# A change to a kernel

A Trainium2 kernel in raw Bass. Each change is traced through the code before it is run; then its result is given, and at the end why.

## The inputs

From the reference program:

~~~python
kernel_name = 'mk_decoder_preln_d1_seqx_r4_75b89a'
~~~

The reference program's inputs, by name, type and shape:

~~~text
x: float32 [4, 512, 512]
ctx_1024: float32 [4, 512, 256]
L0_attn_Wq: float32 [512, 2048]
L0_attn_Wk: float32 [512, 128]
L0_attn_Wv: float32 [512, 128]
L0_attn_Wo: float32 [2048, 512]
L0_xattn_in_proj_w: float32 [512, 256]
L0_xattn_conv_w: float32 [512, 1, 4]
L0_xattn_conv_b: float32 [512]
L0_xattn_x_proj_w: float32 [48, 512]
L0_xattn_dt_proj_w: float32 [512, 16]
L0_xattn_dt_proj_b: float32 [512]
L0_xattn_A_log: float32 [512, 16]
L0_xattn_D: float32 [512]
L0_ffn_gate_w: float32 [32, 512]
L0_ffn_gate_bias: float32 [32]
L0_ffn_fc1_w: float32 [256, 512]
L0_ffn_fc2_w: float32 [512, 256]
L0_ffn_w1: float32 [32, 256, 256]
L0_ffn_w2: float32 [32, 256, 256]
L0_ffn_shared_up_w: float32 [1024, 512]
L0_ffn_shared_down_w: float32 [512, 1024]
~~~

## The kernel

This version passes the check below. Parts that the changes do not touch are left out, as marked.

~~~python
from contextlib import ExitStack
import concourse.bass as bass
from concourse import mybir
F32 = mybir.dt.float32
F32R = mybir.dt.float32r
ACT = mybir.ActivationFunctionType
ALU = mybir.AluOpType
AX_X = mybir.AxisListType.X
P = 128
T = 512
HI, LO = 0, 1
XK_KHI, XK_KLO, XK_ROWS = 8, 9, 10
DT, DTU, Y0 = 0, 1, 2
EPS = 1e-5
class Dims:
    def __init__(self, x, ctx_in, wq, wk, in_proj, xproj, dtproj, a_log, w1):
        self.B, _, self.D = x.shape
        self.C = ctx_in.shape[2]
        self.HD = wk.shape[1]
        self.H = wq.shape[1] // self.HD
        self.KT = self.D // P
        self.CT = self.C // P
        self.ST = T // P
        self.R = dtproj.shape[1]
        self.N = a_log.shape[1]
        self.E, self.I, self.L = w1.shape
def split_matmul(pe, out, lhs_hi, lhs_lo, rhs_hi, rhs_lo, start, stop):
    pe.matmul(out, lhs_hi, rhs_hi, start=start, stop=False)
    pe.matmul(out, lhs_hi, rhs_lo, start=False, stop=False)
    return pe.matmul(out, lhs_lo, rhs_hi, start=False, stop=stop)
def split_matmuls(pe, out, lhs, rhs):
    n = len(lhs)
# ... lines 33 to 38 stand in the diff
        dve.bn_stats(stats[:, s], src[:, s]).then_inc(chain, 1)
    for s in range(tiles):
        dve.wait_ge(chain, n0 + s + 1)
        dve.bn_aggr(mv[:, s], stats[:, s]).then_inc(chain, 1)
    n = n0 + 2 * tiles
    dve.wait_ge(chain, n)
    dve.tensor_scalar(sc[:, 0], mv[:, :, 1], EPS, None, ALU.add).then_inc(var_ok, 1)
    dve.wait_ge(std_ok, std_count)
    dve.reciprocal(sc[:, 2], sc[:, 1]).then_inc(chain, 1)
    dve.wait_ge(chain, n + 1)
    dve.tensor_tensor(sc[:, 3], sc[:, 0], sc[:, 2], ALU.mult).then_inc(chain, 1)
    dve.wait_ge(chain, n + 2)
    dve.tensor_tensor(sc[:, 4], sc[:, 1], sc[:, 3], ALU.add).then_inc(chain, 1)
    dve.wait_ge(chain, n + 3)
    dve.tensor_scalar(sc[:, 3], sc[:, 4], 0.5, None, ALU.mult).then_inc(chain, 1)
    dve.wait_ge(chain, n + 4)
    dve.reciprocal(sc[:, 5], sc[:, 3]).then_inc(chain, 1)
    dve.wait_ge(chain, n + 5)
# ... lines 57 to 63 stand in the diff
        ps = lambda n: ctx.enter_context(nc.psum_tensor(n, [P, T], F32))
        ident = g.ident
        wraw = sb("wraw", [P, KT, HD * 2])
        wk_sp = sb("wk_sp", [P, 2, KT, HD], F32R)
        wv_sp = sb("wv_sp", [P, 2, KT, HD], F32R)
        wi_nat = sb("wi_nat", [P, KT, dm.C])
        wi_t = sb("wi_t", [P, CT, dm.D])
        xp_nat = sb("xp_nat", [R + 2 * N, dm.D])
        xp_t = sb("xp_t", [P, KT, R + 2 * N])
        dp_nat = sb("dp_nat", [P, KT, R])
        dp_t = sb("dp_t", [R, dm.D])
        cw = sb("cw", [P, KT, 4])
        cb = sb("cb", [P, KT])
        db = sb("db", [P, KT])
        dsk = sb("dsk", [P, KT])
        alog = sb("alog", [P, KT, N])
# ... lines 80 to 85 stand in the diff
        mv = sb("mv", [P, ST, 2])
        sc = sb("sc", [P, 6, ST])
        xk = sb("xk", [P, XK_ROWS, T], F32R)
# ... lines 89 to 93 left out
        acc = sb("acc", [P, KT, T])
# ... lines 95 to 100 left out
        mam = sb("mam", [P, 3, KT, T])
        tpx = [ps("tpx0"), ps("tpx1")]
        cps, kps, vps, mps = ps("cps"), ps("kps"), ps("vps"), ps("mps")
# ... lines 104 to 116 stand in the diff
            sp.sem_inc(xk_st, 16)
            sp.sem_inc(v_st, 16)
            sp.sem_inc(mam_st, 16)
            sp.sem_inc(bc_st, 32)
            sp.sem_inc(wq_st, 32)
            sp.dma_start(x_nat[:], x[0].rearrange("(s p) f -> p s f", p=P)).then_inc(x_in, 16)
            sp.dma_start(c_nat[:], ctx_in[0].rearrange("(s p) f -> p s f", p=P)).then_inc(c_in, 16)
            for dst, src in ((wi_nat[:], in_proj.rearrange("(k p) c -> p k c", p=P)), (xp_nat[:], xproj),
                             (dp_nat[:], dtproj.rearrange("(k p) r -> p k r", p=P)),
                             (wraw[:, :, 0:HD], Wk.rearrange("(k p) d -> p k d", p=P)),
                             (wraw[:, :, HD:2 * HD], Wv.rearrange("(k p) d -> p k d", p=P)),
                             (cw[:], conv_w.rearrange("(k p) o j -> p k (o j)", p=P)),
                             (cb[:], conv_b.rearrange("(k p) -> p k", p=P)),
                             (db[:], dt_b.rearrange("(k p) -> p k", p=P)),
# ... lines 131 to 137 stand in the diff
                sp.wait_ge(wq_h, b + 1)
# ... lines 139 to 144 stand in the diff
                sp.wait_ge(k_lo, b + 2)
                sp.dma_start(scr.xk[b], xk[:].bitcast(F32)).then_inc(xk_st, 16)
                sp.wait_ge(xd_ok, b + 1)
                for two in range(2):
                    sp.dma_start(bc_v[b, two], xdbl[R + two * N:R + (two + 1) * N, :]).then_inc(bc_st, 16)
                sp.wait_ge(dtu_ok, b + 2)
                sp.wait_ge(y0_ok, b * 4 + 4)
                sp.dma_start(scr.mam[b], mam[:]).then_inc(mam_st, 16)
            for b in range(B - 1):
                weights(b)
                sp.wait_ge(xn_ok, b * 4 + 4)
                sp.dma_start(x_nat[:], x[b + 1].rearrange("(s p) f -> p s f", p=P)).then_inc(x_in, 16)
                sp.wait_ge(c_ps, b * 2 + 2)
                sp.dma_start(c_nat[:], ctx_in[b + 1].rearrange("(s p) f -> p s f", p=P)).then_inc(c_in, 16)
                stores(b)
# ... lines 160 to 165 stand in the diff
            sp.wait_ge(bc_st, 32 * B + 32)
        @block.gpsimd
        def _(pool):
            pool.sem_inc(cor_ok, 1)
            pool.sem_inc(dt_ok, 1)
            pool.sem_inc(dtu_ok, 1)
            pool.memset(ident[:], 0.0).then_inc(ident0, 1)
            pool.memset(x_pad[:, :, 0:3], 0.0).then_inc(zpad, 1)
            pool.wait_ge(ident0, 1)
            pool.affine_select(out=ident[:], in_=ident[:], compare_op=ALU.not_equal, fill=1.0, base=0,
                               pattern=[[-1, P]], channel_multiplier=1).then_inc(ident1, 1)
# ... lines 177 to 182 stand in the diff
                pool.wait_ge(cor_ok, b + 2)
                pool.wait_ge(mam_st, b * 16 + 16)
                pool.tensor_tensor(mam[:, DT], vraw[:], ew[:], ALU.add).then_inc(dt_ok, 1)
                pool.wait_ge(dt_ok, b + 2)
                pool.wait_ge(u_ok, b * 4 + 4 + 4)
                pool.tensor_tensor(mam[:, DTU], mam[:, DT], u[:], ALU.mult).then_inc(dtu_ok, 1)
        @block.scalar
        def _(act):
# ... lines 191 to 195 left out
            act.copy(wi_t[:, 0], tpx[0][:]).then_inc(w_sb, 1)
            act.wait_ge(w_tp, 2)
            act.copy(wi_t[:, 1], tpx[1][:]).then_inc(w_sb, 1)
            act.wait_ge(w_tp, 3)
            act.copy(xp_t[:], cps[:, 0:KT * (R + 2 * N)]).then_inc(w_sb, 1)
            act.wait_ge(w_tp, 4)
            act.copy(dp_t[:], kps[0:R, :]).then_inc(w_sb, 1)
# ... lines 203 to 208 stand in the diff
                    if k == 0:
                        act.wait_ge(xk_st, b * 16 + 16)
                    act.wait_ge(tpx_ps, b * 4 + k + 1 + 4)
                    act.copy(xk[:, k], tpx[k % 2][:]).then_inc(xk_hi, 1)
                for k in range(CT):
                    act.wait_ge(c_ps, b * 2 + k + 1)
                    act.copy(c_t[:, k], cps[:]).then_inc(ct_ok, 1)
                for e in range(KT):
                    act.wait_ge(x_ps, b * 4 + e + 1)
                    act.wait_ge(conv, b * 16 + 13 + e)
                    act.copy(x_pad[:, e, 3:3 + T], xps[e % 2][:]).then_inc(xpad_ok, 1)
                act.wait_ge(k_ps, b + 1)
                act.copy(xk[:, XK_KHI], kps[:]).then_inc(k_hi, 1)
                act.wait_ge(v_ps, b * 2 + 1)
                act.copy(v_t[:], vps[:]).then_inc(v_sb, 1)
                act.wait_ge(v_ps, b * 2 + 2)
                act.wait_ge(v_st, b * 16 + 16)
                act.copy(v_nat[:], vps[:]).then_inc(v_sb, 1)
                for e in range(KT):
                    if e == 0:
                        act.wait_ge(m_ps, b * 5 + 1)
                        act.wait_ge(dtu_ok, b + 1)
                    act.wait_ge(conv, b * 16 + 12 + e + 1 + 16)
                    act.activation(u[:, e], acc[:, e], ACT.Silu).then_inc(u_ok, 1)
                act.wait_ge(m_ps, b * 5 + 1 + 5)
                act.wait_ge(bc_st, b * 32 + 32)
                act.copy(xdbl[:], mps[0:R + 2 * N, :]).then_inc(xd_ok, 1)
                act.wait_ge(av, b + 1)
                act.activation(ea[:], ea[:], ACT.Exp).then_inc(e_ok, 1)
                act.wait_ge(e_ok, b + 1)
                act.wait_ge(r_ok, b + 1)
                act.activation(el[:], ea[:], ACT.Ln, bias=1.0).then_inc(l_ok, 1)
                act.wait_ge(mam_st, b * 16 + 16)
# ... lines 242 to 304 left out
        def _(pe):
# ... lines 306 to 322 left out
            with pe.Fori(0, B) as b:
# ... lines 324 to 346 left out
                split_matmuls(pe, kps[:], [(wk_sp[:, HI, k], wk_sp[:, LO, k]) for k in range(KT)], rhs).then_inc(k_ps, 1)
                pe.wait_ge(v_sb, b * 2 + 1)
                split_matmuls(pe, vps[:], [(wv_sp[:, HI, k], wv_sp[:, LO, k]) for k in range(KT)], rhs).then_inc(v_ps, 1)
# ... lines 350 to 354 left out
                pe.wait_ge(dv, b * 4 + 1)
# ... lines 356 to 358 left out
                pe.wait_ge(xd_ok, b + 1)
                for e in range(KT):
# ... lines 361 to 728 stand in the diff
    with ExitStack() as ctx:
        sb = lambda n, s, d=F32: ctx.enter_context(nc.sbuf_tensor(n, s, d))
        ident = g.ident
        up_n = sb("up_n", [P, SJ, dm.D])
        dn_n = sb("dn_n", [P, KT, S])
        f1_n = sb("f1_n", [P, LT, dm.D])
        f2_n = sb("f2_n", [P, KT, L])
        gt_n = sb("gt_n", [E, dm.D])
        wps = [ctx.enter_context(nc.psum_tensor(f"wps{i}", [P, T], F32)) for i in range(4)]
        gt_in, f1_in, f2_in, up_in, dn_in, w_ps, w_hi, w_lo = [
            ctx.enter_context(nc.semaphore("w_" + n)) for n in "gt_in f1_in f2_in up_in dn_in w_ps w_hi w_lo".split()]
# ... lines 740 to 781 left out
def gate_route_shared(nc, dm, g, gate_bias, scr):
    B, KT, ST, E, L, S = dm.B, dm.KT, dm.ST, dm.E, dm.L, dm.S
    LT, SJ = L // P, S // P
    G, TOPG, TOPK, ROUTED = 4, 2, 8, 2.5
# ... lines 786 to 788 left out
        sb = lambda n, s, d=F32: ctx.enter_context(nc.sbuf_tensor(n, s, d))
# ... lines 790 to 1030 left out
def routed_experts(nc, dm, g, w1, w2, scr):
    E, I, L, B = dm.E, dm.I, dm.L, dm.B
# ... lines 1033 to 1037 left out
    with ExitStack() as ctx:
        sb = lambda n, s, d=F32: ctx.enter_context(nc.sbuf_tensor(n, s, d))
# ... lines 1040 to 1045 left out
        rc = sb("rc", [P, 2, T])
# ... lines 1047 to 1052 left out
        (wt_ps, w_hi, w_lo, z_ps, r_ok, c_ok, h_ok, hh_ok, hl_ok, y_ps, ye_hi, ye_lo) = [
            ctx.enter_context(nc.semaphore("e_" + n)) for n in names]
# ... lines 1055 to 1183 left out
def routed_output(nc, dm, g, scr, out):
    B, ST, LT = dm.B, dm.ST, dm.L // P
    with ExitStack() as ctx:
        part = ctx.enter_context(nc.sbuf_tensor("part", [P, B, ST, T], F32))
        ops = [ctx.enter_context(nc.psum_tensor(f"o{i}", [P, T], F32)) for i in range(4)]
        o_ps, o_ok, o_st = [ctx.enter_context(nc.semaphore("o_" + n)) for n in "ps ok st".split()]
        p_in = [ctx.enter_context(nc.semaphore(f"o_in{b}")) for b in range(B)]
        block = ctx.enter_context(nc.Block())
        @block.sync
        def _(sp):
            for b in range(B):
                sp.dma_start(part[:, b], scr.part[b]).then_inc(p_in[b], 16)
            for b in range(B):
                sp.wait_ge(o_ok, (b + 1) * ST)
                sp.dma_start(out[b].rearrange("(s p) f -> p s f", p=P), part[:, b]).then_inc(o_st, 16)
            sp.wait_ge(o_st, 16 * B)
        @block.tensor
        def _(pe):
            for n in range(B * ST):
# ... lines 1203 to 1205 left out
                split_matmuls(pe, ops[n % 4][:], [(g.yl[:, HI, l, c], g.yl[:, LO, l, c]) for l in range(LT)],
                              [(g.fc2_t[:, HI, l], g.fc2_t[:, LO, l]) for l in range(LT)]).then_inc(o_ps, 1)
        @block.vector
        def _(dve):
            for n in range(B * ST):
# ... lines 1211 to 1214 left out
                dve.tensor_tensor(part[:, b, s], part[:, b, s], ops[n % 4][:], ALU.add).then_inc(o_ok, 1)
class Held:
    pass
class Scratch:
    pass
def program(nc, a, out):
    dm = Dims(a["x"], a["ctx_1024"], a["L0_attn_Wq"], a["L0_attn_Wk"], a["L0_xattn_in_proj_w"], a["L0_xattn_x_proj_w"],
              a["L0_xattn_dt_proj_w"], a["L0_xattn_A_log"], a["L0_ffn_w1"])
    dm.S = a["L0_ffn_shared_up_w"].shape[0]
# ... lines 1224 to 1229 stand in the diff
    scr.bc = dram("bc", [dm.B, dm.N, 2, T])
    scr.x1 = dram("x1", [dm.B, P, dm.ST, dm.D])
    scr.part = dram("part", [dm.B, P, dm.ST, dm.D])
    scr.cw = dram("cw", [dm.E, dm.B * T])
    scr.y = dram("y", [dm.B, P, dm.KT, T])
    with ExitStack() as ctx:
        g = Held()
# ... lines 1237 to 1245 stand in the diff
        with ExitStack() as shared:
            held = lambda n, s: shared.enter_context(nc.sbuf_tensor(n, s, F32R))
# ... lines 1248 to 1250 left out
            g.dn_t = held("dn_t", [P, 2, dm.S // P, dm.D])
# ... lines 1252 to 1254 left out
        g.yl = ctx.enter_context(nc.sbuf_tensor("yl", [P, 2, dm.L // P, dm.B * T], F32R))
# ... lines 1256 to 1274 left out
~~~

## The check

Each version is built for the chip and then run in the instruction-level simulator with its race detector on. The run must end, and the outputs must be finite and agree with the reference within bounds. A version can fail by a data race, a semaphore race, a deadlock, NaN or inf, wrong values, a read of memory that it has not written, or a refusal by the build. The simulator fills memory that was never written with NaN and refuses most reads of bytes that still belong to an earlier tile.

## Change 1, to the kernel above

~~~diff
--- before.py
+++ after.py
@@ -33,6 +33,9 @@
     for k in range(n):
         last = split_matmul(pe, out, *lhs[k], *rhs[k], k == 0, k == n - 1)
     return last
+def free_semaphores(nc, sems):
+    nc.clear_and_free_semaphores(sems)
+    nc.all_engine_barrier()
 def layer_norm(dve, chain, n0, src, dst, stats, mv, sc, var_ok, std_ok, std_count, done):
     tiles = src.shape[1]
     for s in range(tiles):
@@ -57,7 +60,7 @@
     for s in range(tiles):
         done(dve.tensor_scalar(dst[:, s], src[:, s], mv[:, s, 0:1], sc[:, 5, s:s + 1], ALU.subtract, ALU.mult))
     return n + 5
-def prepare(nc, dm, g, x, ctx_in, Wq, Wk, Wv, in_proj, conv_w, conv_b, xproj, dtproj, dt_b, a_log, d_skip, scr):
+def prepare(nc, dm, g, x, ctx_in, Wq, Wk, Wv, Wo, in_proj, conv_w, conv_b, xproj, dtproj, dt_b, a_log, d_skip, scr):
     B, KT, ST, CT, N, R, H, HD = dm.B, dm.KT, dm.ST, dm.CT, dm.N, dm.R, dm.H, dm.HD
     with ExitStack() as ctx:
         sb = lambda n, s, d=F32: ctx.enter_context(nc.sbuf_tensor(n, s, d))
@@ -80,6 +83,8 @@
         wq_in = sb("wq_in", [P, H * HD])
         wq_hi = sb("wq_hi", [P, H * HD], F32R)
         wq_lo = sb("wq_lo", [P, H * HD], F32R)
+        wo_in = sb("wo_in", [P, H // B, dm.D])
+        wo_sp = sb("wo_sp", [P, H // B, 2, dm.D], F32R)
         x_nat = sb("x_nat", [P, ST, T])
         xn = sb("xn", [P, ST, T])
         stats = sb("stats", [P, ST, 6])
@@ -104,13 +109,15 @@
         xps = [ps("xps0"), ps("xps1")]
         names = ("w_in wq_ld wq_h wq_l wq_st ident0 ident1 w_tp w_sb w_spl zpad a_ok x_in c_in xn_ok var_ok "
                  "std_ok tpx_ps xk_hi xk_lo k_ps k_hi k_lo v_ps v_sb c_ps ct_ok x_ps xpad_ok conv u_ok m_ps "
-                 "xd_ok dv av e_ok l_ok w_ok r_ok cor_ok dt_ok dtu_ok y0_ok chain xk_st v_st mam_st bc_st lmin").split()
+                 "xd_ok dv av e_ok l_ok w_ok r_ok cor_ok dt_ok dtu_ok y0_ok chain xk_st v_st mam_st bc_st lmin wo_ld wo_h wo_l wo_st").split()
         (w_in, wq_ld, wq_h, wq_l, wq_st, ident0, ident1, w_tp, w_sb, w_spl, zpad, a_ok, x_in, c_in, xn_ok, var_ok,
          std_ok, tpx_ps, xk_hi, xk_lo, k_ps, k_hi, k_lo, v_ps, v_sb, c_ps, ct_ok, x_ps, xpad_ok, conv, u_ok, m_ps,
          xd_ok, dv, av, e_ok, l_ok, w_ok, r_ok, cor_ok, dt_ok, dtu_ok, y0_ok, chain, xk_st, v_st, mam_st,
-         bc_st, lmin) = [ctx.enter_context(nc.semaphore("p_" + n)) for n in names]
+         bc_st, lmin, wo_ld, wo_h, wo_l, wo_st) = sems = [nc.alloc_semaphore("p_" + n) for n in names]
+        ctx.callback(free_semaphores, nc, sems)
         block = ctx.enter_context(nc.Block())
         bc_v = scr.bc.rearrange("b n two t -> b two n t")
+        wo_v = scr.wo.rearrange("(b h) p two f -> b p h two f", b=B)
         wq_v = scr.wq.rearrange("h p two k c -> k two p h c")
         @block.sync
         def _(sp):
@@ -131,7 +138,10 @@
                              (dsk[:], d_skip.rearrange("(k p) -> p k", p=P)),
                              (alog[:], a_log.rearrange("(k p) n -> p k n", p=P))):
                 sp.dma_start(dst, src, allow_slow_non_contiguous=True).then_inc(w_in, 16)
+            sp.sem_inc(wo_st, 16)
             def weights(b):
+                sp.wait_ge(wo_st, b * 16 + 16)
+                sp.dma_start(wo_in[:], Wo.rearrange("(b h p) f -> b p h f", p=P, b=B)[b]).then_inc(wo_ld, 16)
                 sp.wait_ge(wq_st, b * 32 + 32)
                 sp.dma_start(wq_in[:], Wq.rearrange("(k p) n -> k p n", p=P)[b]).then_inc(wq_ld, 16)
             def stores(b):
@@ -139,6 +149,8 @@
                 sp.dma_start(wq_v[b, HI], wq_hi[:].bitcast(F32).rearrange("p (h c) -> p h c", c=HD)).then_inc(wq_st, 16)
                 sp.wait_ge(wq_l, b + 1)
                 sp.dma_start(wq_v[b, LO], wq_lo[:].bitcast(F32).rearrange("p (h c) -> p h c", c=HD)).then_inc(wq_st, 16)
+                sp.wait_ge(wo_l, b + 1)
+                sp.dma_start(wo_v[b], wo_sp[:].bitcast(F32)).then_inc(wo_st, 16)
                 sp.wait_ge(v_sb, b * 2 + 3)
                 sp.dma_start(scr.v[b], v_nat[:]).then_inc(v_st, 16)
                 sp.wait_ge(xk_lo, b * 4 + 4 + 2)
@@ -160,6 +172,7 @@
             weights(B - 1)
             stores(B - 1)
             sp.wait_ge(wq_st, 32 * B + 32)
+            sp.wait_ge(wo_st, 16 * B + 16)
             sp.wait_ge(mam_st, 16 * B + 16)
             sp.wait_ge(xk_st, 16 * B + 16)
             sp.wait_ge(v_st, 16 * B + 16)
@@ -177,6 +190,8 @@
             with pool.Fori(0, B) as b:
                 pool.wait_ge(wq_h, b + 1)
                 pool.tensor_tensor(wq_lo[:], wq_in[:], wq_hi[:].bitcast(F32), ALU.subtract).then_inc(wq_l, 1)
+                pool.wait_ge(wo_h, b + 1)
+                pool.tensor_tensor(wo_sp[:, :, LO], wo_in[:], wo_sp[:, :, HI].bitcast(F32), ALU.subtract).then_inc(wo_l, 1)
                 pool.wait_ge(lmin, b + 1)
                 pool.tensor_tensor(ew[:], ea[:], ew[:], ALU.subtract).then_inc(cor_ok, 1)
                 pool.wait_ge(r_ok, b + 2)
@@ -203,6 +218,9 @@
             act.wait_ge(w_in, 160)
             act.activation(alog[:], alog[:], ACT.Exp).then_inc(a_ok, 1)
             with act.Fori(0, B) as b:
+                act.wait_ge(wo_ld, b * 16 + 16)
+                act.wait_ge(wo_st, b * 16 + 16)
+                act.copy(wo_sp[:, :, HI], wo_in[:]).then_inc(wo_h, 1)
                 act.wait_ge(var_ok, b + 1)
                 act.activation(sc[:, 1], sc[:, 0], ACT.Sqrt).then_inc(std_ok, 1)
                 for k in range(KT):
@@ -361,368 +379,355 @@
                     if e:
                         pe.wait_ge(dv, b * 4 + e + 1)
                     pe.matmul(mps[:], dp_t[:, e * P:e * P + P], xdbl[0:R, :], start=True, stop=True).then_inc(m_ps, 1)
-def attention_and_scan(nc, dm, g, x, Wo, scr):
+def attention_and_scan(nc, dm, g, x, scr):
     B, KT, ST, N, H, HD = dm.B, dm.KT, dm.ST, dm.N, dm.H, dm.HD
     GH = 4
+    STEPS = GH * ST
     TPB = H // GH
     TURNS = B * TPB
     NG = N // TPB
     PIECES = NG * KT
     SCALE = float(HD) ** -0.5
-    RING = 4
+    DA, HB, ADD_LAG = 4, 8, 4
+    T_LAG, V_LAG = 5, 6
+    OUT0 = V_LAG
+    PROJECT = {0: [(1, 0)], 1: [(1, 1)], 2: [(1, 2), (1, 3)], 5: [(2, 0), (2, 1)], 6: [(2, 2), (2, 3)],
+               10: [(3, k) for k in range(KT)], 12: [(4, 0)], 13: [(4, 1)], 14: [(4, 2), (4, 3)]}
+    Q_OUT = {3: 1, 7: 2, 11: 3, 15: 4}
+    SCANS = [1, 1, 1, 0, 0, 1, 2, 2, 2, 2, 1, 0, 1, 1, 1, 0]
+    FIRST_SCAN = [sum(SCANS[:i]) for i in range(STEPS + 1)]
     with ExitStack() as ctx:
         sb = lambda n, s, d=F32: ctx.enter_context(nc.sbuf_tensor(n, s, d))
         ps = lambda n: ctx.enter_context(nc.psum_tensor(n, [P, T], F32))
         ident = g.ident
         xk_s = sb("xk_s", [P, 2, XK_ROWS, T], F32R)
         wq_s = sb("wq_s", [P, GH, 2, KT, HD], F32R)
-        wo_s = sb("wo_s", [P, 2, GH, dm.D])
+        wo_s = sb("wo_s", [P, GH, 2, dm.D], F32R)
         v_s = sb("v_s", [P, T])
         q_s = sb("q_s", [P, 2, 2, T], F32R)
         p_s = sb("p_s", [P, 2, ST, T])
         pt_s = sb("pt_s", [P, 2, T])
-        o_s = sb("o_s", [P, GH, T])
-        xa = sb("xa", [P, 2, ST, T])
-        mam_s = sb("mam_s", [P, 2, 3, KT, T])
-        d_a = sb("d_a", [P, RING, T])
-        hb = sb("hb", [P, RING, T])
+        o_s = sb("o_s", [P, GH, 2, T], F32R)
+        xa = sb("xa", [P, ST, T])
+        mam_s = sb("mam_s", [P, 3, KT, T])
+        d_a = sb("d_a", [P, DA, T])
+        hb = sb("hb", [P, HB, T])
         bcs = sb("bcs", [P, 2, 2, T])
-        nmax = sb("nmax", [P, GH * ST])
-        rsum = sb("rsum", [P, GH * ST])
-        rinv = sb("rinv", [P, GH * ST])
+        nmax = sb("nmax", [P, STEPS])
+        rsum = sb("rsum", [P, STEPS])
+        rinv = sb("rinv", [P, STEPS])
         qps, ops = ps("qps"), ps("ops")
         sps = [ps("sps0"), ps("sps1")]
         tps = [ps("tps0"), ps("tps1")]
         ups = [ps("ups0"), ps("ups1")]
-        names = ("xk_in v_in wo_in x_in mam_in q_ps q_hi q_lo s_ps smax p_exp rc p_nrm t_ps pt_sb pv o_sb out_ps acc "
-                 "m_da m_dbu m_scan m_prod m_add x1_st y_st").split()
-        (xk_in, v_in, wo_in, x_in, mam_in, q_ps, q_hi, q_lo, s_ps, smax, p_exp, rc, p_nrm, t_ps, pt_sb, pv, o_sb,
-         out_ps, acc, m_da, m_dbu, m_scan, m_prod, m_add, x1_st, y_st) = [
+        names = ("xk_in wo_in x_in q_ps q_hi q_lo s_ps smax p_exp rc p_nrm t_ps pt_sb pv o_hi o_lo out_ps acc "
+                 "m_da m_dbu m_scan m_prod m_add x1_st").split()
+        (xk_in, wo_in, x_in, q_ps, q_hi, q_lo, s_ps, smax, p_exp, rc, p_nrm, t_ps, pt_sb, pv, o_hi, o_lo,
+         out_ps, acc, m_da, m_dbu, m_scan, m_prod, m_add, x1_st) = [
             ctx.enter_context(nc.semaphore("a_" + n)) for n in names]
-        wq_in = [ctx.enter_context(nc.semaphore(f"a_wq_in{j}")) for j in range(GH)]
-        bc_in = [ctx.enter_context(nc.semaphore(f"a_bc_in{j}")) for j in range(2)]
+        several = lambda n, m: [ctx.enter_context(nc.semaphore(f"a_{n}{j}")) for j in range(m)]
+        wq_in, bc_in, v_in = several("wq_in", GH), several("bc_in", 2), several("v_in", ST)
+        dt_in, y_in, y_st = several("dt_in", KT), several("y_in", KT), several("y_st", KT)
         block = ctx.enter_context(nc.Block())
-        PLAN = [2, 5, 3, 3, 3]
-        FIRST = [sum(PLAN[:i]) for i in range(5)]
-        def part(i):
-            return range(FIRST[i], FIRST[i] + PLAN[i])
         @block.sync
         def _(sp):
             def load_xk(b):
                 sp.dma_start(xk_s[:, b % 2].bitcast(F32), scr.xk[b]).then_inc(xk_in, 16)
             def load_wq(G):
                 sp.dma_start(wq_s[:, G % GH].bitcast(F32), scr.wq[G % H]).then_inc(wq_in[G % GH], 16)
+            def load_wo(it):
+                h0 = it % TPB * GH
+                sp.dma_start(wo_s[:].bitcast(F32), scr.wo[h0:h0 + GH].rearrange("h p two f -> p h two f"))\
+                    .then_inc(wo_in, 16)
             def load_bc(n):
                 sp.dma_start(bcs[:, n % 2], scr.bc[n // N, n % N].rearrange("(o t) c -> o t c", o=1)
                              .to_broadcast([P, 2, T])).then_inc(bc_in[n % 2], 16)
-            def load_mam(b):
-                sp.dma_start(mam_s[:, b % 2], scr.mam[b]).then_inc(mam_in, 16)
-            def load_x(b):
-                sp.dma_start(xa[:, b % 2], x[b].rearrange("(s p) f -> p s f", p=P)).then_inc(x_in, 16)
-            def load_wo(it):
-                h0 = it % TPB * GH
-                sp.dma_start(wo_s[:, it % 2], Wo[h0 * HD:(h0 + GH) * HD, :].rearrange("(h p) f -> p h f", p=P))\
-                    .then_inc(wo_in, 16)
+            def load_dt(b, k):
+                sp.dma_start(mam_s[:, DT:DTU + 1, k], scr.mam[b, :, DT:DTU + 1, k]).then_inc(dt_in[k], 16)
+            def load_y(b, k):
+                sp.dma_start(mam_s[:, Y0, k], scr.mam[b, :, Y0, k]).then_inc(y_in[k], 16)
+            def store_y(b, k):
+                sp.dma_start(scr.y[b, :, k], mam_s[:, Y0, k]).then_inc(y_st[k], 16)
+            def load_v(b, t):
+                sp.dma_start(v_s[:, t * P:t * P + P], scr.v[b, :, t * P:t * P + P]).then_inc(v_in[t], 16)
             load_wq(0)
             load_xk(0)
             load_bc(0)
-            load_mam(0)
-            for G in range(1, GH):
+            for k in range(KT):
+                load_dt(0, k)
+            load_wq(1)
+            load_bc(1)
+            for k in range(KT):
+                load_y(0, k)
+            for G in range(2, GH):
                 load_wq(G)
-            load_bc(1)
-            sp.dma_start(v_s[:], scr.v[0]).then_inc(v_in, 16)
-            load_x(0)
+            for t in range(ST):
+                load_v(0, t)
+            sp.wait_ge(q_ps, 1)
+            load_wq(GH)
+            load_wo(0)
+            sp.dma_start(xa[:], x[0].rearrange("(s p) f -> p s f", p=P)).then_inc(x_in, 16)
             for it in range(TURNS):
+                b = it // TPB
+                new = it % TPB == 0
                 for j in range(GH):
                     G = it * GH + j
+                    if new and j == 0 and b:
+                        for k in range(KT):
+                            sp.wait_ge(m_scan, it * PIECES - KT + k + 1 + DA)
+                            load_dt(b, k)
+                        for k in range(KT):
+                            sp.wait_ge(m_add, it * PIECES - KT + k + 1 + HB)
+                            store_y(b - 1, k)
+                        for k in range(KT):
+                            sp.wait_ge(y_st[k], 16 * b)
+                            load_y(b, k)
                     if 2 <= G + 1 < TURNS * NG:
                         sp.wait_ge(m_prod, G * KT)
                         load_bc(G + 1)
-                    if G + GH < B * H:
-                        sp.wait_ge(q_ps, G + 1)
-                        load_wq(G + GH)
-                    if j == 0 and it:
-                        sp.wait_ge(pv, G * ST + 2)
-                        sp.dma_start(v_s[:], scr.v[it // TPB]).then_inc(v_in, 16)
-                    b = it // TPB
-                    if j == 1:
-                        if it >= 2:
-                            sp.wait_ge(out_ps, (it - 1) * ST + 4)
-                            sp.wait_ge(wo_in, it * 16)
+                    if G + 1 + GH < B * H:
+                        sp.wait_ge(q_ps, G + 2)
+                        load_wq(G + 1 + GH)
+                    if new and j == 1:
+                        if b:
+                            for t in range(ST):
+                                sp.wait_ge(pv, it * STEPS - ST + t + 1 + 2)
+                                load_v(b, t)
+                        if b + 1 < B:
+                            if b:
+                                sp.wait_ge(s_ps, it * STEPS + 8)
+                                sp.wait_ge(xk_in, 16 * (b + 1))
+                            load_xk(b + 1)
+                    if j == 2 and it:
+                        sp.wait_ge(out_ps, it * ST + 4)
                         load_wo(it)
-                    if it % TPB == 0 and j == 1 and b + 1 < B:
-                        if b:
-                            sp.wait_ge(s_ps, it * GH * ST + 8)
-                            sp.wait_ge(xk_in, 16 * (b + 1))
-                        load_xk(b + 1)
-                    if it % TPB == 0 and j == 2 and b:
+                    if j == 3 and new and b:
                         sp.wait_ge(acc, it * ST + 2)
-                        sp.dma_start(scr.x1[b - 1], xa[:, (b - 1) % 2]).then_inc(x1_st, 16)
-                        sp.wait_ge(m_add, it * PIECES + 4)
-                        sp.dma_start(scr.y[b - 1], mam_s[:, (b - 1) % 2, Y0]).then_inc(y_st, 16)
-                    if it % TPB == 0 and j == 3 and b + 1 < B:
-                        if b:
-                            sp.wait_ge(x1_st, 16 * b)
-                            sp.wait_ge(x_in, 16 * (b + 1))
-                        load_x(b + 1)
-                        if b:
-                            sp.wait_ge(y_st, 16 * b)
-                            sp.wait_ge(mam_in, 16 * (b + 1))
-                        load_mam(b + 1)
-            sp.wait_ge(m_add, TURNS * PIECES + 4)
-            sp.dma_start(scr.y[B - 1], mam_s[:, (B - 1) % 2, Y0]).then_inc(y_st, 16)
+                        sp.dma_start(scr.x1[b - 1], xa[:]).then_inc(x1_st, 16)
+                        sp.wait_ge(x1_st, 16 * b)
+                        sp.dma_start(xa[:], x[b].rearrange("(s p) f -> p s f", p=P)).then_inc(x_in, 16)
+            for k in range(KT):
+                sp.wait_ge(m_add, TURNS * PIECES - KT + k + 1 + HB)
+                store_y(B - 1, k)
             sp.wait_ge(acc, TURNS * ST + 2)
-            sp.dma_start(scr.x1[B - 1], xa[:, (B - 1) % 2]).then_inc(x1_st, 16)
+            sp.dma_start(scr.x1[B - 1], xa[:]).then_inc(x1_st, 16)
             sp.wait_ge(x1_st, 16 * B)
-            sp.wait_ge(y_st, 16 * B)
+            for k in range(KT):
+                sp.wait_ge(y_st[k], 16 * B)
+        class Turn:
+            def __init__(self, it, g4, g16, first=False, final=False, tail=False):
+                self.it, self.g4, self.g16, self.first, self.final, self.tail = it, g4, g16, first, final, tail
+            def has(self, i):
+                return not (self.first and i < 0) and not (self.tail and i >= 0) and not (self.final and i >= STEPS)
         def turns(eng, body):
-            body(0, 0, 0, 0, 0, True, False)
-            with eng.Fori(1, TURNS) as it:
-                body(it, eng.snap(it * GH), eng.snap(it * PIECES), eng.snap(it // TPB % 2),
-                     eng.snap((it - 1) // TPB % 2), False, False)
-            body(TURNS, TURNS * GH, TURNS * PIECES, 0, (TURNS - 1) // TPB % 2, False, True)
+            body(Turn(0, 0, 0, first=True))
+            with eng.Fori(1, TURNS - 1) as it:
+                body(Turn(it, eng.snap(it * GH), eng.snap(it * STEPS)))
+            body(Turn(TURNS - 1, (TURNS - 1) * GH, (TURNS - 1) * STEPS, final=True))
+            body(Turn(TURNS, TURNS * GH, TURNS * STEPS, tail=True))
         @block.tensor
         def _(pe):
             pe.sem_inc(s_ps, 8)
             pe.sem_inc(t_ps, 8)
             pe.sem_inc(pv, 2)
             pe.sem_inc(out_ps, 4)
-            def project(it, g4, slot, j):
-                pe.wait_ge(wq_in[j], it * 16 + 16)
-                pe.wait_ge(q_lo, g4 + (j + 1))
-                if j == 0:
-                    pe.wait_ge(xk_in, it // TPB * 16 + 16)
-                split_matmuls(pe, qps[:], [(wq_s[:, j, HI, k], wq_s[:, j, LO, k]) for k in range(KT)],
-                              [(xk_s[:, slot, k], xk_s[:, slot, 4 + k]) for k in range(KT)]).then_inc(q_ps, 1)
-            def scores(g4, g16, slot, j, s):
-                i = j * ST + s
+            def project(u, slot, j, k):
+                if k == 0:
+                    pe.wait_ge(wq_in[j % GH], (u.it + j // GH) * 16 + 16)
+                    pe.wait_ge(q_lo, u.g4 + (j + 1))
+                last = split_matmul(pe, qps[:], wq_s[:, j % GH, HI, k], wq_s[:, j % GH, LO, k], xk_s[:, slot, k],
+                                    xk_s[:, slot, 4 + k], k == 0, k == KT - 1)
+                if k == KT - 1:
+                    last.then_inc(q_ps, 1)
+            def scores(u, slot, i):
+                j, s = divmod(i, ST)
                 if s == 0:
-                    pe.wait_ge(q_lo, g4 + (j + 2))
-                pe.wait_ge(p_exp, g16 + (i + 1))
+                    pe.wait_ge(q_lo, u.g4 + (j + 2))
+                pe.wait_ge(p_exp, u.g16 + (i + 1))
                 c = slice(s * P, s * P + P)
                 split_matmul(pe, sps[s % 2][:], q_s[:, j % 2, HI, c], q_s[:, j % 2, LO, c], xk_s[:, slot, XK_KHI],
                              xk_s[:, slot, XK_KLO], True, True).then_inc(s_ps, 1)
-            def transpose(g16, j, t):
-                i = j * ST + t
+            def transpose(u, i):
+                j, t = i // ST, i % ST
                 if t == 0:
-                    pe.wait_ge(p_nrm, g16 + (j * ST + ST))
-                pe.wait_ge(pt_sb, g16 + (i + 1))
+                    pe.wait_ge(p_nrm, u.g16 + (i + ST))
+                pe.wait_ge(pt_sb, u.g16 + (i + 1))
                 for s in range(ST):
                     last = pe.transpose(tps[t % 2][:, s * P:s * P + P], p_s[:, j % 2, s, t * P:t * P + P], ident[:])
                 last.then_inc(t_ps, 1)
-            def values(it, g4, g16, j, t):
-                i = j * ST + t
+            def values(u, i):
+                j, t = i // ST, i % ST
+                if j % GH == 0:
+                    pe.wait_ge(v_in[t], (u.it + j // GH) // TPB * 16 + 16)
                 if t == 0:
-                    if j == 0:
-                        pe.wait_ge(v_in, it * 16 + 16)
-                    pe.wait_ge(o_sb, g4 + (j + 1))
-                pe.wait_ge(pt_sb, g16 + (i + 3))
+                    pe.wait_ge(o_lo, u.g4 + (j + 1))
+                pe.wait_ge(pt_sb, u.g16 + (i + 3))
                 pe.matmul(ops[:], v_s[:, t * P:t * P + P], pt_s[:, t % 2], start=t == 0, stop=t == ST - 1)\
                     .then_inc(pv, 1)
-            def output(it, g4, g16, s):
+            def output(u, s):
                 if s == 0:
-                    pe.wait_ge(o_sb, g4 + 1)
-                    pe.wait_ge(wo_in, it * 16)
-                pe.wait_ge(acc, g4 + (s - ST + 1))
-                for h in range(GH):
-                    last = pe.matmul(ups[s % 2][:], o_s[:, h, s * P:s * P + P], wo_s[:, (it - 1) % 2, h],
-                                     start=h == 0, stop=h == GH - 1)
-                last.then_inc(out_ps, 1)
-            def body(it, g4, g16, slot, prev, first, last):
-                if not last:
-                    project(it, g4, slot, 0)
-                if not first:
-                    for t in range(ST):
-                        transpose(g16, -1, t)
-                        if t:
-                            values(it, g4, g16, -1, t - 1)
-                    values(it, g4, g16, -1, ST - 1)
-                if not last:
-                    project(it, g4, slot, 1)
-                for s in range(ST):
-                    if not last:
-                        scores(g4, g16, slot, 0, s)
-                    if not first:
-                        output(it, g4, g16, s)
-                if last:
-                    return
-                for j in range(1, GH):
-                    for s in range(ST):
-                        scores(g4, g16, slot, j, s)
-                        transpose(g16, j - 1, s)
-                        if s:
-                            values(it, g4, g16, j - 1, s - 1)
-                    values(it, g4, g16, j - 1, ST - 1)
-                    if j + 1 < GH:
-                        project(it, g4, slot, j + 1)
+                    pe.wait_ge(o_lo, u.g4 + 1)
+                    pe.wait_ge(wo_in, u.it * 16)
+                pe.wait_ge(acc, u.g4 + (s - ST + 1))
+                c = slice(s * P, s * P + P)
+                split_matmuls(pe, ups[s % 2][:], [(o_s[:, h, HI, c], o_s[:, h, LO, c]) for h in range(GH)],
+                              [(wo_s[:, h, HI], wo_s[:, h, LO]) for h in range(GH)]).then_inc(out_ps, 1)
+            def body(u):
+                if u.first:
+                    pe.wait_ge(xk_in, 16)
+                    for k in range(KT):
+                        project(u, 0, 0, k)
+                if not u.tail:
+                    slot = u.it // TPB % 2
+                    slot = slot if u.first or u.final else pe.snap(slot)
+                    after = (u.it + 1) // TPB % 2
+                    after = after if u.first or u.final else pe.snap(after)
+                for i in range(STEPS):
+                    if u.has(i):
+                        scores(u, slot, i)
+                    if u.has(i - T_LAG):
+                        transpose(u, i - T_LAG)
+                    for j, k in PROJECT.get(i, ()):
+                        if u.has(j * ST) and not u.tail:
+                            if j == GH and k == 0:
+                                pe.wait_ge(xk_in, (u.it + 1) // TPB * 16 + 16)
+                            project(u, after if j == GH else slot, j, k)
+                    if u.has(i - V_LAG):
+                        values(u, i - V_LAG)
+                    if not u.first and OUT0 <= i < OUT0 + ST:
+                        output(u, i - OUT0)
             turns(pe, body)
         @block.scalar
         def _(act):
             act.sem_inc(p_exp, 2)
             act.sem_inc(pt_sb, 2)
-            act.sem_inc(o_sb, 1)
-            def q_high(g4, g16, j):
-                act.wait_ge(q_ps, g4 + (j + 1))
-                act.wait_ge(s_ps, g16 + (j * ST + 4))
+            def q_high(u, j):
+                act.wait_ge(q_ps, u.g4 + (j + 1))
+                act.wait_ge(s_ps, u.g16 + (j * ST + 4))
                 act.activation(q_s[:, j % 2, HI], qps[:], ACT.Copy, scale=SCALE).then_inc(q_hi, 1)
-            def exps(g16, j, s):
-                i = j * ST + s
+            def exps(u, i):
+                j, s = divmod(i, ST)
                 if s == 0:
-                    act.wait_ge(t_ps, g16 + (j * ST + 4))
-                act.wait_ge(smax, g16 + (i + 1))
+                    act.wait_ge(t_ps, u.g16 + (i + 4))
+                act.wait_ge(smax, u.g16 + (i + 1))
                 act.activation(p_s[:, j % 2, s], sps[s % 2][:], ACT.Exp, bias=nmax[:, i:i + 1],
                                accum_out=rsum[:, i:i + 1]).then_inc(p_exp, 1)
-            def pt_out(g16, j, t):
-                i = j * ST + t
-                act.wait_ge(t_ps, g16 + (i + 1 + 8))
-                act.wait_ge(pv, g16 + (i + 1))
-                act.copy(pt_s[:, t % 2], tps[t % 2][:]).then_inc(pt_sb, 1)
-            def o_out(g4, g16, j):
-                if j == 0:
-                    act.wait_ge(out_ps, g4 + 4)
-                act.wait_ge(pv, g16 + (j * ST + ST + 2))
-                act.copy(o_s[:, j % GH], ops[:]).then_inc(o_sb, 1)
-            def decay(it, g16, slot, k):
-                if k == 0:
-                    act.wait_ge(mam_in, it // TPB * 16 + 16)
-                act.wait_ge(m_scan, g16 + (k + 1))
-                n = it % TPB * NG + k // KT
-                act.activation(d_a[:, k % RING], mam_s[:, slot, DT, k % KT], ACT.Exp,
+            def pt_out(u, i):
+                act.wait_ge(t_ps, u.g16 + (i + 1 + 8))
+                act.wait_ge(pv, u.g16 + (i + 1))
+                act.copy(pt_s[:, i % 2], tps[i % 2][:]).then_inc(pt_sb, 1)
+            def o_high(u, j):
+                act.wait_ge(out_ps, u.g4 + j // GH * ST + 4)
+                act.wait_ge(pv, u.g16 + (j * ST + ST + 2))
+                act.copy(o_s[:, j % GH, HI], ops[:]).then_inc(o_hi, 1)
+            def decay(u, k):
+                if k < KT:
+                    act.wait_ge(dt_in[k], u.it // TPB * 16 + 16)
+                act.wait_ge(m_scan, u.g16 + (k + 1))
+                n = u.it % TPB * NG + k // KT
+                act.activation(d_a[:, k % DA], mam_s[:, DT, k % KT], ACT.Exp,
                                scale=g.a_neg[:, n, k % KT:k % KT + 1]).then_inc(m_da, 1)
-            def body(it, g4, g16, slot, prev, first, last):
-                pieces = [iter(part(i)) if not last else iter(()) for i in range(5)]
-                def decays(i, n=1):
-                    for k in range(n):
-                        m = next(pieces[i], None)
-                        if m is not None:
-                            decay(it, g16, slot, m)
-                if not last:
-                    q_high(g4, g16, 0)
-                if not first:
-                    for t in range(ST):
-                        pt_out(g16, -1, t)
-                        if t % 2 == 0:
-                            decays(0)
-                    o_out(g4, g16, -1)
-                decays(0, 9)
-                if last:
-                    return
-                q_high(g4, g16, 1)
-                decays(1)
-                for s in range(ST):
-                    exps(g16, 0, s)
-                    decays(1)
-                for j in range(1, GH):
-                    for s in range(ST):
-                        pt_out(g16, j - 1, s)
-                        exps(g16, j, s)
-                        decays(1 + j)
-                    o_out(g4, g16, j - 1)
-                    if j + 1 < GH:
-                        q_high(g4, g16, j + 1)
+            def body(u):
+                if u.first:
+                    q_high(u, 0)
+                for i in range(STEPS):
+                    if i in Q_OUT and not u.tail and u.has(Q_OUT[i] * ST):
+                        q_high(u, Q_OUT[i])
+                    if i % ST == V_LAG % ST and u.has(i - V_LAG - ST):
+                        o_high(u, (i - V_LAG - ST) // ST)
+                    if not u.tail:
+                        for k in range(FIRST_SCAN[i], FIRST_SCAN[i + 1]):
+                            decay(u, k)
+                        exps(u, i)
+                    if u.has(i - T_LAG):
+                        pt_out(u, i - T_LAG)
             turns(act, body)
         @block.vector
         def _(dve):
             dve.sem_inc(q_lo, 1)
+            dve.sem_inc(o_lo, 1)
             dve.sem_inc(acc, 2)
-            dve.sem_inc(m_scan, 4)
-            def q_low(g4, j):
-                dve.wait_ge(q_hi, g4 + (j + 1))
+            dve.sem_inc(m_scan, DA)
+            def q_low(u, j):
+                dve.wait_ge(q_hi, u.g4 + (j + 1))
                 dve.scalar_tensor_tensor(q_s[:, j % 2, LO], qps[:], SCALE, q_s[:, j % 2, HI].bitcast(F32),
                                          ALU.mult, ALU.subtract).then_inc(q_lo, 1)
-            def row_max(g16, j, s):
-                i = j * ST + s
-                dve.wait_ge(s_ps, g16 + (i + 1 + 8))
-                dve.tensor_reduce(nmax[:, i:i + 1], sps[s % 2][:], axis=AX_X, op=ALU.max, negate=True).then_inc(smax, 1)
-            def normalise(g16, j, s):
-                i = j * ST + s
-                dve.wait_ge(p_exp, g16 + (i + 1 + 2))
-                dve.reciprocal(rinv[:, i:i + 1], rsum[:, i:i + 1]).then_inc(rc, 1)
-                dve.wait_ge(rc, g16 + (i + 1))
-                dve.tensor_scalar(p_s[:, j % 2, s], p_s[:, j % 2, s], rinv[:, i:i + 1], None, ALU.mult)\
-                    .then_inc(p_nrm, 1)
-            def add_out(it, g4, prev, s):
+            def row_max(u, i):
+                dve.wait_ge(s_ps, u.g16 + (i + 1 + 8))
+                dve.tensor_reduce(nmax[:, i:i + 1], sps[i % 2][:], axis=AX_X, op=ALU.max, negate=True).then_inc(smax, 1)
+            def normalise(u, i):
+                s = i % ST
+                dve.wait_ge(p_exp, u.g16 + (i + 1 + 2))
+                dve.reciprocal(rinv[:, i % STEPS:i % STEPS + 1], rsum[:, i % STEPS:i % STEPS + 1]).then_inc(rc, 1)
+                dve.wait_ge(rc, u.g16 + (i + 1))
+                dve.tensor_scalar(p_s[:, i // ST % 2, s], p_s[:, i // ST % 2, s], rinv[:, i % STEPS:i % STEPS + 1], None,
+                                  ALU.mult).then_inc(p_nrm, 1)
+            def o_low(u, j):
+                dve.wait_ge(o_hi, u.g4 + (j + 1))
+                dve.tensor_tensor(o_s[:, j % GH, LO], ops[:], o_s[:, j % GH, HI].bitcast(F32), ALU.subtract)\
+                    .then_inc(o_lo, 1)
+            def add_out(u, s):
                 if s == 0:
-                    dve.wait_ge(x_in, (it - 1) // TPB * 16 + 16)
-                dve.wait_ge(out_ps, g4 + (s + 1))
-                dve.wait_ge(acc, g4 + (s - ST + 2))
-                dve.tensor_tensor(xa[:, prev, s], ups[s % 2][:], xa[:, prev, s], ALU.add).then_inc(acc, 1)
-            def scan(g16, k):
-                dve.wait_ge(m_da, g16 + (k + 1))
-                dve.wait_ge(m_dbu, g16 + (k + 1))
-                dve.tensor_tensor_scan(hb[:, k % RING], d_a[:, k % RING], hb[:, k % RING], 0.0, ALU.mult, ALU.add)\
+                    dve.wait_ge(x_in, (u.it - 1) // TPB * 16 + 16)
+                dve.wait_ge(out_ps, u.g4 + (s + 1))
+                dve.wait_ge(acc, u.g4 + (s - ST + 2))
+                dve.tensor_tensor(xa[:, s], ups[s % 2][:], xa[:, s], ALU.add).then_inc(acc, 1)
+            def scan(u, k):
+                dve.wait_ge(m_da, u.g16 + (k + 1))
+                dve.wait_ge(m_dbu, u.g16 + (k + 1))
+                dve.tensor_tensor_scan(hb[:, k % HB], d_a[:, k % DA], hb[:, k % HB], 0.0, ALU.mult, ALU.add)\
                     .then_inc(m_scan, 1)
-            def times_c(g16, k):
-                dve.wait_ge(m_scan, g16 + (k + 1 + 4))
-                dve.tensor_tensor(hb[:, k % RING], hb[:, k % RING], bcs[:, k // KT % 2, 1], ALU.mult).then_inc(m_prod, 1)
-            def body(it, g4, g16, slot, prev, first, last):
-                pieces = [iter(part(i)) if not last else iter(()) for i in range(5)]
-                def scans(i, n=1):
-                    for k in range(n):
-                        m = next(pieces[i], None)
-                        if m is not None:
-                            scan(g16, m)
-                            if m or not first:
-                                times_c(g16, m - 1)
-                if not last:
-                    q_low(g4, 0)
-                scans(0, 9)
-                if last:
-                    times_c(g16, -1)
-                else:
-                    q_low(g4, 1)
-                scans(1)
-                for s in range(ST):
-                    if not last:
-                        row_max(g16, 0, s)
-                    scans(1)
-                    if not last and s:
-                        normalise(g16, 0, s - 1)
-                    if not first:
-                        add_out(it, g4, prev, s)
-                if last:
-                    return
-                normalise(g16, 0, ST - 1)
-                for j in range(1, GH):
-                    for s in range(ST):
-                        row_max(g16, j, s)
-                        scans(1 + j)
-                        if s:
-                            normalise(g16, j, s - 1)
-                    normalise(g16, j, ST - 1)
-                    if j + 1 < GH:
-                        q_low(g4, j + 1)
+            def times_c(u, k):
+                dve.wait_ge(m_scan, u.g16 + (k + 1 + DA))
+                dve.tensor_tensor(hb[:, k % HB], hb[:, k % HB], bcs[:, k // KT % 2, 1], ALU.mult).then_inc(m_prod, 1)
+            def body(u):
+                if u.first:
+                    q_low(u, 0)
+                if u.tail:
+                    normalise(u, -1)
+                    times_c(u, -1)
+                for i in range(STEPS):
+                    if i in Q_OUT and not u.tail and u.has(Q_OUT[i] * ST):
+                        q_low(u, Q_OUT[i])
+                    if not u.tail:
+                        row_max(u, i)
+                    if i % ST == V_LAG % ST and u.has(i - V_LAG - ST):
+                        o_low(u, (i - V_LAG - ST) // ST)
+                    if not u.tail:
+                        if u.has(i - 1):
+                            normalise(u, i - 1)
+                        for k in range(FIRST_SCAN[i], FIRST_SCAN[i + 1]):
+                            scan(u, k)
+                            if u.has(k - 1):
+                                times_c(u, k - 1)
+                    if not u.first and OUT0 <= i < OUT0 + ST:
+                        add_out(u, i - OUT0)
             turns(dve, body)
         @block.gpsimd
         def _(pool):
-            pool.sem_inc(m_add, 4)
-            def dbu(it, g16, slot, k):
-                if k == 0:
-                    pool.wait_ge(mam_in, it // TPB * 16 + 16)
+            pool.sem_inc(m_add, HB)
+            def dbu(u, k):
                 n = k // KT
+                if k < KT:
+                    pool.wait_ge(dt_in[k], u.it // TPB * 16 + 16)
                 if k % KT == 0:
-                    pool.wait_ge(bc_in[n % 2], it * (NG // 2 * 16) + (n // 2 + 1) * 16)
-                pool.wait_ge(m_add, g16 + (k + 1))
-                pool.tensor_tensor(hb[:, k % RING], mam_s[:, slot, DTU, k % KT], bcs[:, n % 2, 0], ALU.mult)\
-                    .then_inc(m_dbu, 1)
-            def add_y(g16, slot, k):
-                pool.wait_ge(m_prod, g16 + (k + 1))
-                pool.wait_ge(m_add, g16 + (k + 1))
-                y = mam_s[:, slot, Y0, k % KT]
-                pool.tensor_tensor(y, y, hb[:, k % RING], ALU.add).then_inc(m_add, 1)
-            def body(it, g4, g16, slot, prev, first, last):
-                for k in range(PIECES if not last else 2):
-                    if not last:
-                        dbu(it, g16, slot, k)
-                    if k >= 2:
-                        add_y(g16, slot, k - 2)
-                    elif not first:
-                        add_y(g16, prev, k - 2)
-            for b in range(B):
-                body(b * TPB, b * H, b * TPB * PIECES, b % 2, (b - 1) % 2, b == 0, False)
-                with pool.Fori(b * TPB + 1, (b + 1) * TPB) as it:
-                    body(it, None, pool.snap(it * PIECES), b % 2, b % 2, False, False)
-            body(TURNS, None, TURNS * PIECES, 0, (B - 1) % 2, False, True)
+                    pool.wait_ge(bc_in[n % 2], u.it * (NG // 2 * 16) + (n // 2 + 1) * 16)
+                pool.wait_ge(m_add, u.g16 + (k + 1))
+                pool.tensor_tensor(hb[:, k % HB], mam_s[:, DTU, k % KT], bcs[:, n % 2, 0], ALU.mult).then_inc(m_dbu, 1)
+            def add_y(u, k):
+                if 0 <= k < KT:
+                    pool.wait_ge(y_in[k], u.it // TPB * 16 + 16)
+                pool.wait_ge(m_prod, u.g16 + (k + 1))
+                pool.wait_ge(m_add, u.g16 + (k - KT + 1 + HB))
+                y = mam_s[:, Y0, k % KT]
+                pool.tensor_tensor(y, y, hb[:, k % HB], ALU.add).then_inc(m_add, 1)
+            def body(u):
+                for k in range(PIECES):
+                    if u.has(k):
+                        dbu(u, k)
+                    if u.has(k - ADD_LAG):
+                        add_y(u, k - ADD_LAG)
+            turns(pool, body)
 def transposed_weights(nc, dm, g, gate_w, fc1_w, fc2_w, up_w, down_w):
     KT, E, L, S = dm.KT, dm.E, dm.L, dm.S
     LT, SJ = L // P, S // P
@@ -1224,6 +1229,7 @@
     scr = Scratch()
     dram = lambda n, s, d=F32: nc.dram_tensor("s_" + n, s, d, kind="Internal").ap()
     scr.wq = dram("wq", [dm.H, P, 2, dm.KT, dm.HD])
+    scr.wo = dram("wo", [dm.H, P, 2, dm.D])
     scr.xk = dram("xk", [dm.B, P, XK_ROWS, T])
     scr.v = dram("v", [dm.B, P, T])
     scr.mam = dram("mam", [dm.B, P, 3, dm.KT, T])
@@ -1237,9 +1243,10 @@
         g.ident = ctx.enter_context(nc.sbuf_tensor("ident", [P, P], F32))
         g.a_neg = ctx.enter_context(nc.sbuf_tensor("a_neg", [P, dm.N, dm.KT], F32))
         prepare(nc, dm, g, a["x"], a["ctx_1024"], a["L0_attn_Wq"], a["L0_attn_Wk"], a["L0_attn_Wv"],
+                a["L0_attn_Wo"],
                 a["L0_xattn_in_proj_w"], a["L0_xattn_conv_w"], a["L0_xattn_conv_b"], a["L0_xattn_x_proj_w"],
                 a["L0_xattn_dt_proj_w"], a["L0_xattn_dt_proj_b"], a["L0_xattn_A_log"], a["L0_xattn_D"], scr)
-        attention_and_scan(nc, dm, g, a["x"], a["L0_attn_Wo"], scr)
+        attention_and_scan(nc, dm, g, a["x"], scr)
         held = lambda n, s: ctx.enter_context(nc.sbuf_tensor(n, s, F32R))
         g.fc2_t = held("fc2_t", [P, 2, dm.L // P, dm.D])
         g.xl = held("xl", [P, 2, dm.L // P, dm.B * T])
~~~

### Trace

1. Hunks in order.
 - `free_semaphores` is new: it clears the semaphores, then runs an all-engine barrier.
 - `prepare` takes `Wo` and adds `wo_in` (4·512·4 = 8 KiB) and `wo_sp` (16 KiB). It also adds semaphores `wo_ld wo_h wo_l wo_st`, an SP load and store, an ACT copy and a Pool subtract.
 - `attention_and_scan` splits `wo_s` and `o_s` into HI/LO F32R. `xa`, `mam_s` and `wo_s` become single buffers, `hb` gets 8 slots, and per-piece semaphores `dt_in y_in y_st v_in` appear. All engines move to a 16-step software pipeline with a `Turn` object.
 - `program` adds `scr.wo` and changes the calls.

2. Shapes. The code forces B = KT = 4 (`Wq...[b]`). With PIECES sharing `g16` with STEPS = 16, NG = 4. Taking N = 16 gives TPB = 4, H = 16, TURNS = 16. SCANS sums to 16, and FIRST_SCAN is 0,1,2,3,3,3,4,6,8,10,12,13,13,14,15,16,16.

3. Space. Attention takes `xk_s` 40, `wq_s` 16, `wo_s` 16, `v_s` 2, `q_s` 8, `p_s` 16, `pt_s` 4, `o_s` 16, `xa` 8, `mam_s` 24, `d_a` 8, `hb` 16, `bcs` 8: 182 KiB, and 8 PSUM banks. `prepare` grows by 24 KiB; its declarations are partly left out, so no total can be formed. Likely sizes put it a few KiB under about 208, which remains a risk.

4. The `wo` path in `prepare`. SP waits `wo_st` ≥ 16b+16 and loads `wo_in`. ACT waits `wo_ld` and the same `wo_st` value, and writes HI. Pool waits `wo_h` ≥ b+1 and writes LO. SP waits `wo_l` ≥ b+1 and stores. For b=1, `wo_st` is 32 only after store 0 has landed, so neither `wo_in` nor `wo_sp` is overwritten early. Pool is covered through `wo_h`. The last wait is 80 = 16 + 64. The rearranges agree: row (b,h,p) goes to `scr.wo[b*4+h, p]`. All operands are in SBUF, legal for ACT and Pool.

5. Can ACT's new early wait make a cycle? ACT at b+1 needs `weights(b+1)`, which follows `stores(b)`, which needs `y0_ok` and `dtu_ok` of batch b. ACT has finished its batch b by then. A DVE that normalises b+1 before it finishes its own work of b would close a loop. That DVE code is left out, so nothing printed shows one.

6. Semaphore freeing. The callback is pushed before `Block` is entered, so the stack leaves the block first, then clears, then runs the barrier. The tuple and `names` both grow by the same four.

7. Projection and q. First turn: `project(0)` needs `q_lo` ≥ 1, given by `sem_inc`. ACT and DVE do head 0 before the loop. Head 1 is projected at steps 0-2 and drained at 3 before `scores(4)`, which needs `q_lo` g4+3. Head 2 is projected at 5-6 and drained at 7, head 3 at 10 and 11, head 4 at 12-14 and 15. `q_high(4)` waits `s_ps` g16+20 = 8+12, so head 2's scores are done before slot 0 is overwritten. `has(16)` is false in the final turn, so no extra head runs.

8. Softmax chain. `transpose(i)` waits `pt_sb` i+1 = 2 + (i-1): the bank's last evacuation. `pt_out(i)` waits `pv` i+1, so `values(i-2)` is done. `exps(8)` waits `t_ps` 12 = 8+4, head 0's transposes, the last of which PE runs at step 8 after `scores(8)`, needing `pt_out(1)` from ACT step 6 and, for `scores(8)`, `q_high(2)` from ACT step 7. There is no cycle. `normalise(-1)` uses slot 1, column 15, and precedes `transpose(-4)` through `p_nrm` g16. A `rinv` index taken without the modulus would go negative, but `i % STEPS` is written.

9. Values and output. `values(-4)` at step 2 needs `o_lo` g4, which is `o_low(-2)`. DVE does it at step 2 after `row_max(2)`, whose `scores(2)` stands earlier in PE's step. `o_high(-1)` at step 6 waits `pv` g16+2, met at PE step 5. `output(0)` needs `o_lo` g4+1, so all four heads are ready. ACT's head 0 write at step 10 waits `out_ps` g4+4, after outputs 0..3 of steps 6-9. DVE's LO write follows `o_hi`. `ops` is read by ACT, then DVE, then rewritten after `o_lo`, so no bank is shared at once. The subtract has one PSUM input.

10. `ups`. Output index (it-1)·4+s waits `acc` g4+s-3 = index+1 = 2 + (index-1), the add two earlier. `add_out` waits index+2, its own predecessor.

11. Single `wo_s`. `load_wo(it)` waits `out_ps` 4·it+4, counting the outputs of turn `it`, the last readers. Turn `it` waits `wo_in` 16·it, i.e. loads 0..it-1. The tail needs 256, from 16 loads.

12. Single `xa`. At it=4, j=3, SP waits `acc` 18 = 2+16, stores, waits `x1_st`, and loads. Turn 5 waits `x_in` 32; turn 4 waits 16. Both agree.

13. Single `mam_s`. At it=4, `load_dt(1,k)` waits `m_scan` 60+k+1+4: scan 60+k is done, and it had waited on `m_da` and `m_dbu`, so both readers are finished. `store_y(0,k)` waits `m_add` 60+k+1+8, and `load_y` waits `y_st[k]`. Pool's `add_y(0)` waits `y_in` 32. Does SP block its own supplier? `add_y(-1)` needs `times_c(-1)`, which follows `scan(0)`, which needs `dt_in[0]`, bc group 0 (loaded in the previous turn) and `dbu(0)`. All come before the y stores.

14. Rings. `dbu(k)` waits `m_add` k+1 = 8 + (k-7), piece k-8. Pool is four behind, so it passes. `decay(k)` waits scan k-4. At ACT step 6 decays 4 and 5 need scans 0 and 1. `load_bc(G+1)` waits `m_prod` 4G, the end of group G-1 in that slot; group 1 waits only on `times_c(-1)` at step 0.

15. `v_s` at it=4. `values(0)` at PE step 6 needs `v_in[0]` 32. SP first waits `m_prod` 68, i.e. `times_c(3)` at DVE step 6. Up to `times_c(3)` that DVE step needs `scores(6)`, `o_hi(-1)`, `exps(5)`, `decay(4)` and `dbu(4)`, none of which needs `values(0)`. Then `pv` 60+t+1+2 is met at PE step 5. The tight spot closes.

16. `wq_s` and `xk_s`. `load_wq(G+5)` waits `q_ps` G+2, project G+1, same slot. `load_xk(b+1)` waits `s_ps` it·16+8, all scores of b-1. `load_xk(1)` follows `q_ps` ≥ 1, which PE reached after `xk_in` 16. The pre-projection waits `xk_in` (it+1)//TPB·16+16 and uses `after`.

17. Tail: PE does transposes -5..-1, values -6..-1 and four outputs. ACT, DVE and Pool have matching pieces, and `store_y(3,k)` waits up to 264 = 256+8, the full count.

18. Weighing. No printed line yields a race, wrong count or cycle. The riskiest new access is the `mam_s` reload, closed by `m_scan`, `m_add` and `y_st[k]`. What remains is `prepare`'s space and the unseen DVE order. The forecast is a pass.

Verdict before the run: it passes the check (chance of passing: 80 in 100).

### Result

The version passed the check.

## Why change 1 passed

A near version failed with a semaphore race:

~~~text
SemaphoreRace: SP (I-710) increments semaphore 124:a_wq_in0 from 0 to 16 but is not ordered after Pool (I-706), which cleared it: on hardware the increment may land before that and be discarded.
~~~

From that version to this one:

~~~diff
--- before.py
+++ after.py
@@ -34,4 +34,7 @@
         last = split_matmul(pe, out, *lhs[k], *rhs[k], k == 0, k == n - 1)
     return last
+def free_semaphores(nc, sems):
+    nc.clear_and_free_semaphores(sems)
+    nc.all_engine_barrier()
 def layer_norm(dve, chain, n0, src, dst, stats, mv, sc, var_ok, std_ok, std_count, done):
     tiles = src.shape[1]
@@ -112,5 +115,5 @@
          xd_ok, dv, av, e_ok, l_ok, w_ok, r_ok, cor_ok, dt_ok, dtu_ok, y0_ok, chain, xk_st, v_st, mam_st,
          bc_st, lmin, wo_ld, wo_h, wo_l, wo_st) = sems = [nc.alloc_semaphore("p_" + n) for n in names]
-        ctx.callback(nc.clear_and_free_semaphores, sems)
+        ctx.callback(free_semaphores, nc, sems)
         block = ctx.enter_context(nc.Block())
         bc_v = scr.bc.rearrange("b n two t -> b two n t")
~~~

The most exposed place is the hand-over from `prepare` to `attention_and_scan`. The `p_` semaphores are now taken with `nc.alloc_semaphore` and given back by a callback that runs after the block has been left.

The near version's callback was `nc.clear_and_free_semaphores` alone. Its message names Pool (I-706) as the clear and SP (I-710) as an increment of 124:a_wq_in0 from 0 to 16. That increment is the completion of `load_wq(0)`, the first DMA SP issues in the next stage. Number 124 was likely a freed `p_` semaphore handed out again. Nothing made SP wait for Pool, so the increment could land first and be wiped. PE's wait on `wq_in[0]` for 16 could then never be met; that outcome was not run.

Here `free_semaphores` runs `nc.all_engine_barrier()` after the clear, so no engine starts the attention stage until Pool has cleared. The two versions differ only in these lines, so the barrier is what closes the race.

The deciding rule, that an increment of a cleared semaphore must be ordered after its clear, comes from the message. The Trainium skill's architecture overview supports the premise: engines run in parallel and synchronise only through semaphores.

On a chip. No chip run of this version is shown, and a pass in the simulator leaves that open.

The trace in hindsight. The forecast was right. Step 6 touched the deciding line, "then clears, then runs the barrier", but never said that the freed numbers are reused or that SP's first load would otherwise race Pool's clear. Step 18 named the `mam_s` reload as riskiest instead.

Step 14 is false in "group 1 waits only on `times_c(-1)`": at it=4 that load also queues behind the `m_add` and `y_st[k]` waits. No cycle follows, since `add_y(-1)` precedes `dbu(4)`.

Step 15 left out SP's wait for `q_ps` 19 before `load_v`; PE meets it at step 6, before `values(0)`.

Step 1 is too broad in "All engines": SP keeps its own loops over `it` and `j` and does not use `Turn`.

Steps 3 and 5 rested on left-out lines. The pass settles the space and deadlock doubts for the build and simulator.

To carry over. When a stage clears and frees semaphores by hand and a later stage allocates its own, check that a barrier or a wait after the clear holds back every engine that uses a reused one, including the one whose DMA makes the first increment.
